# A change to a kernel

A Trainium2 kernel in raw Bass. Each change is traced through the code before it is run; then its result is given, and at the end why.

## The inputs

The reference program's inputs, by name, type and shape:

~~~text
dense_ctx: float32 [512, 16]
ids: int32 [512, 32]
tbl_0: float32 [1250, 32]
tbl_1: float32 [125000, 32]
tbl_2: float32 [125000, 32]
tbl_3: float32 [125000, 32]
tbl_4: float32 [12500, 32]
tbl_5: float32 [12500, 32]
tbl_6: float32 [1250, 32]
tbl_7: float32 [1250, 32]
tbl_8: float32 [125000, 32]
tbl_9: float32 [12500, 32]
tbl_10: float32 [12500, 32]
tbl_11: float32 [125000, 32]
tbl_12: float32 [12500, 32]
tbl_13: float32 [1000, 32]
tbl_14: float32 [125000, 32]
tbl_15: float32 [1000, 32]
tbl_16: float32 [12500, 32]
tbl_17: float32 [125000, 32]
tbl_18: float32 [1000, 32]
tbl_19: float32 [12500, 32]
tbl_20: float32 [1000, 32]
tbl_21: float32 [1000, 32]
tbl_22: float32 [1000, 32]
tbl_23: float32 [1000, 32]
tbl_24: float32 [1250, 32]
tbl_25: float32 [1000, 32]
tbl_26: float32 [1250, 32]
tbl_27: float32 [1000, 32]
tbl_28: float32 [1000, 32]
tbl_29: float32 [1000, 32]
tbl_30: float32 [1250, 32]
tbl_31: float32 [1250, 32]
W_top1: float32 [272, 512]
b_top1: float32 [512]
W_top2: float32 [512, 256]
b_top2: float32 [256]
W_top3: float32 [256, 1]
L0_rec_filter_0: float32 [1, 1024, 128]
L0_rec_filter_1: float32 [1, 4096, 128]
~~~

## The kernel

This version passes the check below.

~~~python
from contextlib import ExitStack
import numpy as np
import concourse.bass as bass
from concourse import mybir
F32 = mybir.dt.float32
F32R = mybir.dt.float32r
I32 = mybir.dt.int32
U32 = mybir.dt.uint32
ALU = mybir.AluOpType
ACT = mybir.ActivationFunctionType
AX = mybir.AxisListType
B, F, D, N, DENSE = 512, 32, 32, 128, 16
TOP1, TOP2 = 512, 256
STACK = 64 + DENSE + 1
TOP_LOADS = 6
P = 128
BT = P // D
GB = 16
DT = P // GB
TILES = B // BT
TG = 4
GROUPS = TILES // TG
COLS = TG * P
KP = 5
SH = P // F
BANK = 512
HB = BANK // N
NK = F // HB
RING = 6
SLOTS = 3
BUFS = 3
LASTK = KP - 1
WHOLE = 1
SPLIT = KP - WHOLE
WARM_UP = 10
FIRST_ROWS = SLOTS * TG
PICKS = {"first": 0, 0: 1, 1: 2, 2: 3, 3: 4, 4: 5}
PICK_ORDER = (4, 0, 1, 2, 3)
W1_LOADS = 4
ACT_BANKS = ((0, 1, 3, 5, 6),) * TG
DVE_BANKS = tuple(tuple(k for k in range(NK) if k not in a) for a in ACT_BANKS)
FOLD = 6
HALVES = 2
def signals(banks, g, u, k):
    if k < 0:
        g, u, k = (g, u - 1, k + NK) if u else (g.plus(-1), TG - 1, k + NK)
    return g.times(sum(map(len, banks)), sum(map(len, banks[:u])) + sum(x <= k for x in banks[u]))
class Group:
    def __init__(self, i, r):
        self.i, self.r = (i if 0 <= r < SLOTS else i + r // SLOTS), r % SLOTS
    def plus(self, n):
        return Group(self.i, self.r + n)
    def times(self, k, add=0):
        return self.i * (SLOTS * k) + (self.r * k + add)
    def uses(self, k):
        return self.i * k + k
def wait(engine, semaphore, value):
    if not isinstance(value, int) or value > 0:
        engine.wait_ge(semaphore, value)
def over_groups(engine, body):
    body(Group(0, 0), 0)
    body(Group(0, 1), 1)
    loops = (GROUPS - 2) // SLOTS - 1
    with engine.Fori(0, loops) as i:
        for r in range(2, 2 + SLOTS):
            body(Group(i, r), None)
    for g in range(2 + SLOTS * loops, GROUPS):
        body(Group(g // SLOTS, g % SLOTS), g)
LAST = Group((GROUPS - 1) // SLOTS, (GROUPS - 1) % SLOTS)
def tower(nc, ids, bounds, copy_of, ones_of_b, picks, table, dense_x, dense_w, w0a, w0b, w1, wt1, wt2, bt2, wt3, y):
    ctx = ExitStack()
    with ctx:
        def sb(name, shape, dt=F32):
            return ctx.enter_context(nc.sbuf_tensor(name, shape, dt))
        def sem(name):
            return ctx.enter_context(nc.semaphore(name))
        et = nc.dram_tensor("et_scratch", [2 * F, B * D], F32, kind="Internal").ap()
        ids_sb = sb("ids_sb", [P, TILES], I32)
        idf = sb("idf", [P, TILES])
        neg = sb("neg", [P, TILES])
        bounds_sb = sb("bounds_sb", [P, 3])
        rows = sb("rows", [P, TILES + TG], U32)
        rows_now = sb("rows_now", [P, SLOTS, TG], U32)
        gat = sb("gat", [P, SLOTS, TG * D])
        es = sb("es", [P, SLOTS, TG, F])
        first = sb("first", [P, COLS])
        second = sb("second", [P, KP, COLS])
        z = sb("z", [P, KP, COLS])
        z_hi = sb("z_hi", [P, KP, COLS], F32R)
        z_lo = sb("z_lo", [P, KP, COLS], F32R)
        copy_sb = sb("copy_sb", [P, 2])
        picks_sb = sb("picks_sb", [P, BT, 2, P + P // 2])
        c_both = sb("c_both", [P, SLOTS, 2 * COLS], F32R)
        w0_sum = sb("w0_sum", [P, KP, N])
        w0_hi = sb("w0_hi", [P, KP, N], F32R)
        w0_lo = sb("w0_lo", [P, KP, N], F32R)
        w1_hi = sb("w1_hi", [P, F, N], F32R)
        w1_lo = sb("w1_lo", [P, F, N], F32R)
        prod = sb("prod", [P, BUFS, F // 2, N, 2])
        csum = sb("csum", [P, SLOTS, N, TG])
        c1_parts = sb("c1_parts", [P, N, TG])
        c1 = sb("c1", [P, SLOTS, N])
        ones_b = sb("ones_b", [P, GB])
        h0 = sb("h0", [P, B])
        dense_x_sb = sb("dense_x_sb", [STACK, B])
        dense_w_sb = sb("dense_w_sb", [STACK, TOP1])
        dense_x_r = sb("dense_x_r", [STACK, B], F32R)
        dense_w_r = sb("dense_w_r", [STACK, TOP1], F32R)
        h0_hi = sb("h0_hi", [P, B], F32R)
        h0_lo = sb("h0_lo", [P, B], F32R)
        h1 = sb("h1", [P, B])
        c1_end = sb("c1_end", [P, TG, N])
        wt1_sb = sb("wt1_sb", [P, 2, TOP1])
        wt1_hi = sb("wt1_hi", [P, 2, TOP1], F32R)
        wt1_lo = sb("wt1_lo", [P, 2, TOP1], F32R)
        wt2_sb = sb("wt2_sb", [P, TOP1 // P, TOP2])
        bt2_sb = sb("bt2_sb", [P, TOP2 // P])
        wt3_sb = sb("wt3_sb", [P, TOP2 // P])
        y_sb = sb("y_sb", [1, B])
        w1_raw, w0_raw = (prod[:, b, :, :, :].rearrange("p a n t -> p (a n t)").rearrange("p (h n) -> p h n", n=N)
                          for b in (2, 1))
        c_hi, c_lo = c_both[:, :, 0:COLS], c_both[:, :, COLS:2 * COLS]
        w0a_sb = w0_raw[:, 0:KP, :]
        w0b_sb = w0_raw[:, KP:2 * KP, :]
        a1_hi, a1_lo = (x[:, 0:TOP1 // P * HB, :].rearrange("p (k h) n -> p k (h n)", h=HB) for x in (w1_hi, w1_lo))
        a2 = second[:, 0:2, :]
        wt2_hi, wt2_lo = (x[:, 0:2, :].rearrange("p a (k n) -> p (a k) n", n=TOP2) for x in (z_hi, z_lo))
        h1_hi, h1_lo = z_hi[:, 3, :], z_lo[:, 3, :]
        ps_y = ctx.enter_context(nc.psum_tensor("ps_y", [P, RING, BANK], F32))
        ps_c = ctx.enter_context(nc.psum_tensor("ps_c", [P, COLS], F32))
        ps_h1 = ctx.enter_context(nc.psum_tensor("ps_h1", [P, B], F32))
        ids_in = sem("ids_in")
        w0_in = sem("w0_in")
        w1_in = [sem(f"w1_in{n}") for n in range(W1_LOADS)]
        top_in = sem("top_in")
        rows_step = sem("rows_step")
        rows_past = sem("rows_past")
        w_ready = sem("w_ready")
        w1_hi_ready = sem("w1_hi_ready")
        w1_lo_ready = sem("w1_lo_ready")
        picks_zeroed = sem("picks_zeroed")
        picks_in = sem("picks_in")
        picked = sem("picked")
        first_copied = sem("first_copied")
        w0_step = sem("w0_step")
        ones_in = sem("ones_in")
        rows_staged = sem("rows_staged")
        pool_passed = sem("pool_passed")
        sp_passed = sem("sp_passed")
        gathered = [sem(f"gathered{s}") for s in range(SLOTS)]
        et_written = sem("et_written")
        pairs_in = [sem(f"pairs_in{k}") for k in range(KP)]
        es_ready = sem("es_ready")
        z_ready = sem("z_ready")
        z_hi_ready = sem("z_hi_ready")
        z_lo_ready = sem("z_lo_ready")
        l0_done = sem("l0_done")
        c_hi_ready = sem("c_hi_ready")
        c_lo_ready = sem("c_lo_ready")
        first_c_hi = sem("first_c_hi")
        first_c_lo = sem("first_c_lo")
        h0_done = sem("h0_done")
        y_ready = sem("y_ready")
        act_scaled = sem("act_scaled")
        dve_scaled = sem("dve_scaled")
        folded = sem("folded")
        reduced = sem("reduced")
        parts_rectified = sem("parts_rectified")
        c1_ready = sem("c1_ready")
        h1_done = sem("h1_done")
        end_rectified = sem("end_rectified")
        h1_hi_ready = sem("h1_hi_ready")
        h1_ready = sem("h1_ready")
        stacked_rest = sem("stacked_rest")
        h1_lo_ready = sem("h1_lo_ready")
        last_h1_lo = sem("last_h1_lo")
        top_hi_ready = sem("top_hi_ready")
        top_lo_ready = sem("top_lo_ready")
        a1_hi_ready = sem("a1_hi_ready")
        a1_lo_ready = sem("a1_lo_ready")
        mm_top = sem("mm_top")
        act_top = sem("act_top")
        y_out = sem("y_out")
        block = ctx.enter_context(nc.Block())
        def buffer_of(g, u):
            return (TG * g.r + u) % BUFS
        def before(g, u, n=1):
            return (g, u - n) if u >= n else (g.plus(-1), u + TG - n)
        def bank_of(g, u, k):
            return (NK * (TG * g.r + u) + k) % RING
        free = [ps_y[:, bank_of(LAST, TG - 1, k), :] for k in range(NK - RING, NK)]
        ps_a1, ps_a2, ps_out = [ps_c[:, :]] + free[:3], free[3:5], free[5]
        early, late = slice(0, GB * (GROUPS - 1)), slice(GB * (GROUPS - 1), B)
        @block.sync
        def _(sp):
            sp.dma_start(ids_sb[:, :], ids).then_inc(ids_in, 16)
            sp.dma_start(bounds_sb[:, :], bounds).then_inc(ids_in, 16)
            def filters(n):
                fields = slice(n * F // W1_LOADS, (n + 1) * F // W1_LOADS)
                sp.dma_start(w1_raw[:, fields, :], w1[:, fields, :]).then_inc(w1_in[n], 16)
            filters(0)
            sp.dma_start(w0a_sb, w0a).then_inc(w0_in, 16)
            sp.dma_start(w0b_sb, w0b).then_inc(w0_in, 16)
            sp.dma_start(copy_sb[:, :], copy_of).then_inc(w0_in, 16)
            sp.wait_ge(picks_zeroed, 1)
            for q in range(BT):
                sp.dma_start(picks_sb[q * F:(q + 1) * F, q, :, :], picks).then_inc(picks_in, 16)
            sp.dma_start(ones_b[:, :], ones_of_b).then_inc(ones_in, 16)
            sp.wait_ge(gathered[0], 16 * TG)
            for n in range(1, W1_LOADS):
                filters(n)
            def stage(g):
                sp.dma_start(rows_now[:, g.r, :], rows[:, bass.ds(g.times(TG), TG)]).then_inc(rows_staged, 16)
            def pairs(g, following=False):
                cols = g.times(COLS)
                sp.wait_ge(gathered[g.r], g.uses(16 * TG))
                sp.sem_inc(sp_passed, 1)
                if following:
                    stage(g.plus(1))
                for copy in range(2):
                    here = et[copy * F:(copy + 1) * F, bass.ds(cols, COLS)].rearrange("f (b c) -> b f c", b=BT)
                    sp.dma_start(here, gat[:, g.r, :]).then_inc(et_written, 16)
                sp.wait_ge(et_written, g.times(32))
                sp.sem_inc(sp_passed, 1)
                wait(sp, z_ready, g.times(KP))
                sp.sem_inc(sp_passed, 1)
                row = B * D
                lead = et[0:1, bass.ds(cols, COLS)]
                def shifted(rows_on, step):
                    return bass.AP(tensor=lead.tensor, offset=lead.offset + rows_on * row,
                                   ap=[[row, F], [step, SH], [1, COLS]])
                sp.dma_start(first[:, :], shifted(0, 0)).then_inc(pairs_in[0], 16)
                for k in range(KP):
                    sp.dma_start(second[:, k, :], shifted(SH * k, row if k < LASTK else 0)).then_inc(pairs_in[k], 16)
            for g in range(1, SLOTS):
                pairs(Group(0, g))
            sp.wait_ge(rows_step, 10)
            sp.wait_ge(rows_past, 1)
            stage(Group(0, SLOTS))
            sp.dma_start(wt1_sb[:, :, :], wt1[0:2 * P, :].rearrange("(k p) n -> p k n", p=P)).then_inc(top_in, 16)
            sp.dma_start(dense_w_sb[:, :], dense_w).then_inc(top_in, 16)
            sp.dma_start(wt2_sb[:, :, :], wt2.rearrange("(k p) n -> p k n", p=P)).then_inc(top_in, 16)
            sp.dma_start(wt3_sb[:, :], wt3).then_inc(top_in, 16)
            sp.dma_start(bt2_sb[:, :], bt2).then_inc(top_in, 16)
            sp.dma_start(dense_x_sb[:, :], dense_x).then_inc(top_in, 16)
            def body(g, number):
                if number is None or number + SLOTS < GROUPS:
                    pairs(g.plus(SLOTS), number is None or number + SLOTS + 1 < GROUPS)
            over_groups(sp, body)
            sp.wait_ge(act_top, 3)
            sp.dma_start(y, y_sb[:, :]).then_inc(y_out, 16)
            sp.wait_ge(y_out, 16)
        @block.gpsimd
        def _(pool):
            def gather(g, tiles):
                if 0 in tiles:
                    pool.wait_ge(es_ready, g.times(1, 1 - SLOTS))
                    wait(pool, et_written, g.times(32, -32 * SLOTS))
                    pool.wait_ge(rows_staged, g.times(16, 16 * (1 - SLOTS)))
                    pool.sem_inc(pool_passed, 1)
                for u in tiles:
                    pool.indirect_dma_start(
                        out=gat[:, g.r, u * D:(u + 1) * D], out_offset=None, in_=table,
                        in_offset=bass.IndirectOffsetOnAxis(ap=rows_now[:, g.r, u:u + 1], axis=0),
                    ).then_inc(gathered[g.r], 16)
            def split_z(g, k):
                pool.wait_ge(z_hi_ready, g.times(SPLIT, k + 1 - WHOLE))
                wait(pool, l0_done, g.times(1))
                nc.gpsimd.tensor_tensor(z_lo[:, k, :], z[:, k, :], z_hi[:, k, :].bitcast(F32),
                                        ALU.subtract).then_inc(z_lo_ready, 1)
            def multiply(g, k):
                pool.wait_ge(pairs_in[k], g.times(32 if k == 0 else 16))
                if k < WHOLE:
                    wait(pool, l0_done, g.times(1))
                else:
                    wait(pool, z_lo_ready, g.times(SPLIT, k + 1 - KP))
                nc.gpsimd.tensor_tensor(z[:, k, :], first[:, :], second[:, k, :], ALU.mult).then_inc(z_ready, 1)
            def fold(g, u):
                last_bank = 2 * FOLD // HB - 1
                pool.wait_ge(act_scaled, signals(ACT_BANKS, g, u, last_bank))
                pool.wait_ge(dve_scaled, signals(DVE_BANKS, g, u, last_bank))
                buf = buffer_of(g, u)
                low, high = prod[:, buf, 0:FOLD // 2, :, :], prod[:, buf, FOLD // 2:FOLD, :, :]
                nc.gpsimd.tensor_tensor(high, high, low, ALU.add).then_inc(folded, 1)
            nc.gpsimd.memset(picks_sb[:, :, :, :], 0.0).then_inc(picks_zeroed, 1)
            pool.wait_ge(rows_step, 5)
            for n in range(FIRST_ROWS):
                pool.indirect_dma_start(
                    out=gat[:, n // TG, n % TG * D:(n % TG + 1) * D], out_offset=None, in_=table,
                    in_offset=bass.IndirectOffsetOnAxis(ap=rows[:, n:n + 1], axis=0),
                ).then_inc(gathered[n // TG], 16)
            Z_AT_FIRST = {0: ((1, 0), (1, 1), (1, 2)), 1: ((1, 3), (1, 4)), 3: ((2, 0),)}
            Z_LO_AT_FIRST = {1: (1,), 2: (2, 3, 4)}
            Z_AT = {0: ((1, 1), (1, 2), (1, 3)), 1: ((1, 4),), 3: ((2, 0),)}
            Z_LO_AT = {1: (1, 2), 2: (3, 4)}
            def body(g, number):
                more = number is None or number + 1 < GROUPS
                for u in range(TG):
                    products = (Z_AT_FIRST if number == 0 else Z_AT).get(u, ())
                    splits = (Z_LO_AT_FIRST if number == 0 else Z_LO_AT).get(u, ()) if more else ()
                    for n in range(max(len(products), len(splits))):
                        if n < len(products) and (number is None or number + products[n][0] < GROUPS):
                            multiply(g.plus(products[n][0]), products[n][1])
                        if n < len(splits):
                            split_z(g.plus(1), splits[n])
                    if u >= 2 and (number is None or number + SLOTS < GROUPS):
                        gather(g.plus(SLOTS), ((0,), (1, 2, 3))[u - 2])
                    fold(g, u)
                    if number == GROUPS - 1 and u < 3:
                        low, whole, high, rounded = remainders[u]
                        pool.wait_ge(top_hi_ready, rounded)
                        nc.gpsimd.tensor_tensor(low, whole, high.bitcast(F32), ALU.subtract).then_inc(top_lo_ready, 1)
            remainders = ((wt1_lo[:, :, :], wt1_sb[:, :, :], wt1_hi[:, :, :], 1), (wt2_lo, wt2_sb[:, :, :], wt2_hi, 4),
                          (h0_lo[:, :], h0[:, :], h0_hi[:, :], 5))
            over_groups(pool, body)
            pool.wait_ge(h1_ready, 1)
            pool.wait_ge(h1_hi_ready, 1)
            nc.gpsimd.tensor_tensor(h1_lo[:, early], h1[:, early], h1_hi[:, early].bitcast(F32),
                                    ALU.subtract).then_inc(h1_lo_ready, 1)
        @block.scalar
        def _(act):
            def split_z(g, k):
                act.wait_ge(z_ready, g.times(KP, k + 1))
                wait(act, l0_done, g.times(1))
                nc.scalar.activation(z_hi[:, k, :], z[:, k, :], ACT.Copy,
                                     scale=copy_sb[:, 0:1] if k == LASTK else 1.0).then_inc(z_hi_ready, 1)
            def rectify_first(tiles, hi_ready):
                act.wait_ge(l0_done, 1)
                cols = slice(tiles.start * P, tiles.stop * P)
                nc.scalar.activation(c_hi[:, 0, cols], ps_c[:, cols], ACT.Relu).then_inc(hi_ready, 1)
            def rectify_hi(g):
                act.wait_ge(l0_done, g.times(1, 1))
                if not isinstance(g.i, int) or g.i > 0:
                    act.wait_ge(h0_done, g.times(1, 1 - SLOTS))
                nc.scalar.activation(c_hi[:, g.r, :], ps_c[:, :], ACT.Relu).then_inc(c_hi_ready, 1)
            def rectify_parts(g):
                act.wait_ge(reduced, g.times(TG * HALVES, TG * HALVES))
                wait(act, c1_ready, g.times(1))
                nc.scalar.activation(c1_parts[:, :, :], csum[:, g.r, :, :], ACT.Relu).then_inc(parts_rectified, 1)
            def round_top(out, whole):
                nc.scalar.activation(out, whole, ACT.Copy).then_inc(top_hi_ready, 1)
            def rectify_end(u):
                act.wait_ge(reduced, LAST.times(TG * HALVES, (u + 1) * HALVES))
                nc.scalar.activation(c1_end[:, u, :], csum[:, LAST.r, :, u], ACT.Relu).then_inc(end_rectified, 1)
            def scale(g, u, k):
                if k == ACT_BANKS[u][0]:
                    if u == 0:
                        act.wait_ge(es_ready, g.times(1, 1))
                    wait(act, reduced, g.times(TG * HALVES, (u + 1 - BUFS) * HALVES))
                act.wait_ge(y_ready, g.times(TG * NK, u * NK + k + 1))
                for j in range(HB):
                    h = HB * k + j
                    last = nc.scalar.activation(prod[:, buffer_of(g, u), h // 2, :, h % 2],
                                                ps_y[:, bank_of(g, u, k), j * N:(j + 1) * N], ACT.Copy,
                                                scale=es[:, g.r, u, h:h + 1])
                last.then_inc(act_scaled, 1)
            def round_w1(banks):
                for k in banks:
                    act.wait_ge(w1_in[k * W1_LOADS // NK], 16)
                    nc.scalar.activation(w1_hi[:, k * HB:(k + 1) * HB, :], w1_raw[:, k * HB:(k + 1) * HB, :],
                                         ACT.Copy).then_inc(w1_hi_ready, 1)
            round_w1((0, 1))
            act.wait_ge(picked, 1)
            nc.scalar.activation(first[:, :], ps_y[:, PICKS["first"], :], ACT.Copy).then_inc(first_copied, 1)
            act.wait_ge(w0_in, 48)
            act.wait_ge(z_ready, 1)
            nc.scalar.activation(z_hi[:, LASTK, :], z[:, LASTK, :], ACT.Copy, scale=copy_sb[:, 0:1]).then_inc(z_hi_ready, SPLIT)
            round_w1((2, 3, 4, 5))
            rectify_first(slice(0, 1), first_c_hi)
            rectify_first(slice(1, TG), c_hi_ready)
            round_w1((6, 7))
            def body(g, number):
                more = number is None or number + 1 < GROUPS
                for u in range(TG):
                    for k in range(NK):
                        if number == 0 and (u, k) == (2, 0):
                            act.wait_ge(w1_lo_ready, NK)
                        if k in ACT_BANKS[u]:
                            scale(g, u, k)
                        for (n, chunk), at in (Z_HI_AT_FIRST if number == 0 else Z_HI_AT).items():
                            if at == (u, k) and (number is None or number + n < GROUPS):
                                split_z(g.plus(n), chunk)
                        if (u, k) == (1, 6) and number != 0:
                            rectify_parts(g.plus(-1))
                        if number == GROUPS - 1 and (u, k) == (0, 4):
                            act.wait_ge(top_in, TOP_LOADS * 16)
                            act.wait_ge(l0_done, GROUPS)
                            round_top(wt1_hi[:, :, :], wt1_sb[:, :, :])
                        if number == GROUPS - 1 and (u, k) == (0, 7):
                            round_top(dense_x_r[:, :], dense_x_sb[:, :])
                        if number == GROUPS - 1 and (u, k) == (1, 2):
                            round_top(dense_w_r[:, :], dense_w_sb[:, :])
                        if number == GROUPS - 1 and (u, k) == (1, 4):
                            round_top(wt2_hi, wt2_sb[:, :, :])
                        if number == GROUPS - 1 and (u, k) == (2, 1):
                            act.wait_ge(h0_done, GROUPS)
                            round_top(h0_hi[:, :], h0[:, :])
                        if number == GROUPS - 1 and (u, k) in ((2, 7), (3, 5)):
                            rectify_end(u - 2)
                        if more and (u, k) == (3, 1):
                            rectify_hi(g.plus(1))
            Z_HI_AT_FIRST = {(1, 1): (0, 5), (1, 2): (0, 7), (1, 3): (1, 1), (1, 4): (1, 5)}
            Z_HI_AT = {(1, 1): (0, 3), (1, 2): (0, 5), (1, 3): (1, 0), (1, 4): (1, 5)}
            over_groups(act, body)
            act.wait_ge(h1_done, GROUPS - 1)
            nc.scalar.activation(h1_hi[:, early], ps_h1[:, early], ACT.Copy).then_inc(h1_hi_ready, 1)
            nc.scalar.activation(h1[:, early], ps_h1[:, early], ACT.Copy).then_inc(h1_ready, 1)
            rectify_end(2)
            rectify_end(3)
            act.wait_ge(h1_done, GROUPS)
            nc.scalar.activation(h1_hi[:, late], ps_h1[:, late], ACT.Copy).then_inc(h1_hi_ready, 1)
            for j in range(TOP1 // P):
                act.wait_ge(mm_top, j + 1)
                nc.scalar.activation(a1_hi[:, j, :], ps_a1[j], ACT.Relu).then_inc(a1_hi_ready, 1)
            for j in range(TOP2 // P):
                act.wait_ge(mm_top, 5 + j)
                nc.scalar.activation(a2[:, j, :], ps_a2[j], ACT.Relu, bias=bt2_sb[:, j:j + 1]).then_inc(act_top, 1)
            act.wait_ge(mm_top, 7)
            nc.scalar.activation(y_sb[:, :], ps_out[0:1, :], ACT.Copy).then_inc(act_top, 1)
        @block.vector
        def _(dve):
            nc.vector.memset(rows[:, TILES:TILES + TG], 0).then_inc(rows_past, 1)
            dve.wait_ge(ids_in, 32)
            for part, at in ((slice(0, FIRST_ROWS), 0), (slice(FIRST_ROWS, TILES), 5)):
                nc.vector.tensor_copy(idf[:, part], ids_sb[:, part]).then_inc(rows_step, 1)
                dve.wait_ge(rows_step, at + 1)
                nc.vector.tensor_scalar(neg[:, part], idf[:, part], 0.0, bounds_sb[:, 1:2], ALU.is_lt,
                                        ALU.mult).then_inc(rows_step, 1)
                dve.wait_ge(rows_step, at + 2)
                nc.vector.tensor_tensor(idf[:, part], idf[:, part], neg[:, part], ALU.add).then_inc(rows_step, 1)
                dve.wait_ge(rows_step, at + 3)
                nc.vector.tensor_scalar(neg[:, part], idf[:, part], 0.0, bounds_sb[:, 0:1], ALU.max,
                                        ALU.min).then_inc(rows_step, 1)
                dve.wait_ge(rows_step, at + 4)
                nc.vector.tensor_scalar(rows[:, part], neg[:, part], bounds_sb[:, 2:3], None, ALU.add).then_inc(rows_step, 1)
            dve.wait_ge(w0_in, 48)
            nc.vector.tensor_tensor(w0_sum[:, :, :], w0a_sb, w0b_sb, ALU.add).then_inc(w0_step, 1)
            dve.wait_ge(w0_step, 1)
            nc.vector.tensor_copy(w0_hi[:, :, :], w0_sum[:, :, :]).then_inc(w0_step, 1)
            dve.wait_ge(w0_step, 2)
            nc.vector.tensor_tensor(w0_lo[:, 0:LASTK, :], w0_sum[:, 0:LASTK, :], w0_hi[:, 0:LASTK, :].bitcast(F32),
                                    ALU.subtract).then_inc(w_ready, 1)
            nc.vector.scalar_tensor_tensor(out=w0_lo[:, LASTK, :], in0=w0_hi[:, LASTK, :].bitcast(F32), scalar=copy_sb[:, 1:2],
                                           in1=w0_sum[:, LASTK, :], op0=ALU.mult, op1=ALU.add).then_inc(w_ready, 1)
            def turn(g):
                dve.wait_ge(gathered[g.r], g.uses(16 * TG))
                nc.vector.transpose(es[:, g.r, :, :], gat[:, g.r, :].rearrange("p (u o d) -> p o u d", u=TG, d=DT)).then_inc(es_ready, 1)
            def multiply_picked(k, place):
                dve.wait_ge(picked, place)
                nc.vector.tensor_tensor(z[:, k, :], first[:, :], ps_y[:, PICKS[k], :], ALU.mult).then_inc(z_ready, 1)
            def rest_first(tiles, lo_ready):
                dve.wait_ge(first_c_hi, 1)
                dve.wait_ge(c_hi_ready, 1)
                cols = slice(tiles.start * P, tiles.stop * P)
                nc.vector.scalar_tensor_tensor(out=c_lo[:, 0, cols], in0=ps_c[:, cols], scalar=0.0,
                                               in1=c_hi[:, 0, cols].bitcast(F32),
                                               op0=ALU.max, op1=ALU.subtract).then_inc(lo_ready, 1)
            def rest_c(g):
                dve.wait_ge(c_hi_ready, g.times(1, 1))
                nc.vector.scalar_tensor_tensor(out=c_lo[:, g.r, :], in0=ps_c[:, :], scalar=0.0, in1=c_hi[:, g.r, :].bitcast(F32),
                                               op0=ALU.max, op1=ALU.subtract).then_inc(c_lo_ready, 1)
            def sum_h0(g):
                dve.wait_ge(c_lo_ready, g.times(1, 1))
                nc.vector.tensor_reduce(
                    h0[:, bass.ds(g.times(GB), GB)],
                    c_both[:, g.r, :].bitcast(F32).rearrange("p (o b d) -> p b o d", b=GB, d=DT),
                    AX.XY, ALU.add).then_inc(h0_done, 1)
            def scale(g, u, k):
                if k == DVE_BANKS[u][0]:
                    if u == 0:
                        dve.wait_ge(es_ready, g.times(1, 1))
                    wait(dve, reduced, g.times(TG * HALVES, (u + 1 - BUFS) * HALVES))
                dve.wait_ge(y_ready, g.times(TG * NK, u * NK + k + 1))
                fields = slice(HB * k, HB * (k + 1))
                pairs = slice(HB // 2 * k, HB // 2 * (k + 1))
                nc.vector.tensor_tensor(
                    prod[:, buffer_of(g, u), pairs, :, :],
                    ps_y[:, bank_of(g, u, k), :].rearrange("p (a n t) -> p a n t", n=N, t=2),
                    es[:, g.r, u, fields].rearrange("p (a t) -> p a t", t=2).unsqueeze(2).to_broadcast([P, HB // 2, N, 2]),
                    ALU.mult).then_inc(dve_scaled, 1)
            def reduce(g, u, half):
                if half == 0:
                    dve.wait_ge(folded, g.times(TG, u + 1))
                    dve.wait_ge(act_scaled, signals(ACT_BANKS, g, u, NK - 1))
                    dve.wait_ge(dve_scaled, signals(DVE_BANKS, g, u, NK - 1))
                maps = slice(half * N // HALVES, (half + 1) * N // HALVES)
                nc.vector.tensor_reduce(csum[:, g.r, maps, u], prod[:, buffer_of(g, u), FOLD // 2:F // 2, maps, :].rearrange("p a n t -> p n a t"),
                                        AX.XY, ALU.add).then_inc(reduced, 1)
            def add_parts(g):
                dve.wait_ge(parts_rectified, g.times(1, 1))
                nc.vector.tensor_reduce(c1[:, g.r, :], c1_parts[:, :, :], AX.X, ALU.add).then_inc(c1_ready, 1)
            def rest_w1(k):
                dve.wait_ge(w1_hi_ready, k + 1)
                part = slice(k * HB, (k + 1) * HB)
                nc.vector.tensor_tensor(w1_lo[:, part, :], w1_raw[:, part, :],
                                        w1_hi[:, part, :].bitcast(F32), ALU.subtract).then_inc(w1_lo_ready, 1)
            rest_w1(0)
            rest_w1(1)
            dve.wait_ge(first_copied, 1)
            for place, k in enumerate(PICK_ORDER):
                multiply_picked(k, place + 2)
                if place in (2, 3):
                    rest_w1(place)
            dve.wait_ge(z_hi_ready, SPLIT)
            nc.vector.tensor_tensor(z_lo[:, LASTK, :], z[:, LASTK, :], z_hi[:, LASTK, :].bitcast(F32),
                                    ALU.subtract).then_inc(z_lo_ready, SPLIT)
            turn(Group(0, 0))
            rest_w1(4)
            rest_w1(5)
            rest_first(slice(0, 1), first_c_lo)
            rest_first(slice(1, TG), c_lo_ready)
            def stack_rest(rounded, whole, at, rows):
                dve.wait_ge(top_hi_ready, at)
                nc.vector.tensor_tensor(rounded[rows, :], whole[rows, :], rounded[rows, :].bitcast(F32),
                                        ALU.subtract).then_inc(stacked_rest, 1)
            def body(g, number):
                more = number is None or number + 1 < GROUPS
                for u in range(TG):
                    for k in range(NK):
                        if number == 0 and u == 0 and k in (0, 3):
                            rest_w1({0: 6, 3: 7}[k])
                        if k in DVE_BANKS[u]:
                            scale(g, u, k)
                        if number == 0 and (u, k) == (1, 2):
                            sum_h0(g)
                        closing = number == GROUPS - 1 and u == 3
                        if k == 2 and closing:
                            reduce(g, 2, 0)
                        elif k == 2 and not (number == 0 and u < 2):
                            reduce(*before(g, u, 2), 1)
                        if (u, k) == (2, 4) and number != 0:
                            add_parts(g.plus(-1))
                        if k == 6 and closing:
                            reduce(g, 2, 1)
                        elif k == 6 and not (number == 0 and u == 0):
                            reduce(*before(g, u), 0)
                        if number == GROUPS - 1 and (u, k) == (2, 7):
                            reduce(g, 1, 1)
                        if number != 0 and (u, k) == (0, 4):
                            sum_h0(g)
                        if number == GROUPS - 1 and (u, k) == (1, 3):
                            stack_rest(dense_x_r, dense_x_sb, 2, slice(32, 32 + DENSE))
                        if number == GROUPS - 1 and (u, k) == (2, 3):
                            stack_rest(dense_w_r, dense_w_sb, 3, slice(64, STACK))
                        if more and (u, k) == (2, 3):
                            turn(g.plus(1))
                        if more and (u, k) == (3, 3):
                            rest_c(g.plus(1))
            over_groups(dve, body)
            for half in range(HALVES):
                reduce(LAST, TG - 1, half)
            dve.wait_ge(h1_hi_ready, 2)
            nc.vector.tensor_tensor(h1_lo[:, late], ps_h1[:, late], h1_hi[:, late].bitcast(F32),
                                    ALU.subtract).then_inc(last_h1_lo, 1)
            for j in range(TOP1 // P):
                dve.wait_ge(a1_hi_ready, j + 1)
                nc.vector.scalar_tensor_tensor(out=a1_lo[:, j, :], in0=ps_a1[j], scalar=0.0, in1=a1_hi[:, j, :].bitcast(F32),
                                               op0=ALU.max, op1=ALU.subtract).then_inc(a1_lo_ready, 1)
        @block.tensor
        def _(pe):
            def layer0(g, k, number=None):
                if k == 0:
                    wait(pe, c_lo_ready, g.times(1))
                if k < WHOLE or (number == 0 and k < LASTK):
                    if number == 0:
                        pe.wait_ge(z_ready, PICK_ORDER.index(k) + 1)
                    else:
                        pe.wait_ge(z_ready, g.times(KP, k + 1))
                    nc.tensor.matmul(ps_c[:, :], w0_sum[:, k, :], z[:, k, :].rearrange("p (b o d) -> p o b d", b=GB, d=DT),
                                     start=(k == 0), stop=False)
                    return
                pe.wait_ge(z_lo_ready, g.times(SPLIT, k + 1 - WHOLE))
                high, low = (x[:, k, :].rearrange("p (b o d) -> p o b d", b=GB, d=DT) for x in (z_hi, z_lo))
                if k == LASTK:
                    nc.tensor.matmul(ps_c[:, :], w0_lo[:, k, :], low, start=False, stop=True).then_inc(l0_done, 1)
                    return
                nc.tensor.matmul(ps_c[:, :], w0_hi[:, k, :], high, start=(k == 0), stop=False)
                nc.tensor.matmul(ps_c[:, :], w0_lo[:, k, :], high, start=False, stop=False)
                nc.tensor.matmul(ps_c[:, :], w0_hi[:, k, :], low, start=False, stop=False)
            def layer1(g, u, k, number, parts=("hi", "lo")):
                if number is None or number > 0 or NK * u + k >= RING:
                    wait(pe, act_scaled, signals(ACT_BANKS, g, u, k - RING))
                    wait(pe, dve_scaled, signals(DVE_BANKS, g, u, k - RING))
                if number == 0 and u == 0:
                    pe.wait_ge(w1_lo_ready, k + 1)
                out = ps_y[:, bank_of(g, u, k), :]
                hi, lo = (x[:, g.r, u * P:(u + 1) * P] for x in (c_hi, c_lo))
                w_hi, w_lo = (x[:, k * HB:(k + 1) * HB, :].rearrange("p h n -> p (h n)") for x in (w1_hi, w1_lo))
                if "hi" in parts:
                    nc.tensor.matmul(out, hi, w_hi, start=True, stop=False)
                    nc.tensor.matmul(out, hi, w_lo, start=False, stop=False)
                if "lo" not in parts:
                    return
                if number == 0 and u == 0 and k == 0:
                    pe.wait_ge(first_c_lo, 1)
                elif k == 0 and u == (1 if number == 0 else 0):
                    pe.wait_ge(c_lo_ready, g.times(1, 1))
                nc.tensor.matmul(out, lo, w_hi, start=False, stop=True).then_inc(y_ready, 1)
            def sum_h1(g):
                pe.wait_ge(c1_ready, g.times(1, 1))
                nc.tensor.matmul(ps_h1[:, bass.ds(g.times(GB), GB)], c1[:, g.r, :], ones_b[:, :],
                                 start=True, stop=True).then_inc(h1_done, 1)
            pe.wait_ge(ones_in, 16)
            pe.wait_ge(w_ready, 2)
            for n in range(WARM_UP):
                nc.tensor.matmul(ps_y[:, 0, :], w0_hi[:, 0, :], w0_hi[:, 0:BANK // N, :].rearrange("p k n -> p (k n)"),
                                 start=True, stop=True)
            pe.wait_ge(picks_in, 16 * BT)
            pe.wait_ge(gathered[0], 16 * TG)
            for load in ("first",) + PICK_ORDER:
                table_of, shift = {"first": (1, 0), LASTK: (1, P // 2)}.get(load) or (0, 16 * load)
                for q in range(BT):
                    last = nc.tensor.matmul(ps_y[:, PICKS[load], q * P:(q + 1) * P], picks_sb[:, q, table_of, shift:shift + P],
                                            gat[:, 0, :], start=True, stop=True)
                last.then_inc(picked, 1)
            for k in range(KP):
                layer0(Group(0, 0), k, 0)
            Z_USED_AT_FIRST = ((1, 1), (1, 6), (2, 2), (2, 5), (2, 7))
            Z_USED_AT = ((0, 6), (1, 6), (2, 1), (2, 4), (2, 6))
            def body(g, number):
                more = number is None or number + 1 < GROUPS
                z_used_at = Z_USED_AT_FIRST if number == 0 else Z_USED_AT
                for u in range(TG):
                    if number == 0 and u == 0:
                        pe.wait_ge(first_c_hi, 1)
                    elif u == (1 if number == 0 else 0):
                        pe.wait_ge(c_hi_ready, g.times(1, 1))
                    for k in range(NK):
                        if number == 0 and u == 0 and k < 2:
                            layer1(g, u, k, number, ("hi",))
                            if k == 1:
                                layer1(g, u, 0, number, ("lo",))
                                layer1(g, u, 1, number, ("lo",))
                        else:
                            layer1(g, u, k, number)
                        if more and (u, k) in z_used_at:
                            layer0(g.plus(1), z_used_at.index((u, k)))
                        if (u, k) == (3, 3) and number != 0:
                            sum_h1(g.plus(-1))
                        if number == GROUPS - 1 and (u, k) == (3, 5):
                            pe.wait_ge(c_lo_ready, GROUPS)
                            pe.wait_ge(top_lo_ready, 3)
                            pe.wait_ge(stacked_rest, 2)
                            top_start(0)
            def top_start(j):
                cols = slice(j * P, (j + 1) * P)
                nc.tensor.matmul(ps_a1[j], dense_w_r[:, cols], dense_x_r[:, :], start=True, stop=False)
                nc.tensor.matmul(ps_a1[j], wt1_hi[:, 0, cols], h0_hi[:, :], start=False, stop=False)
                nc.tensor.matmul(ps_a1[j], wt1_lo[:, 0, cols], h0_hi[:, :], start=False, stop=False)
                nc.tensor.matmul(ps_a1[j], wt1_hi[:, 0, cols], h0_lo[:, :], start=False, stop=False)
            def add_h1(j, columns, weights, values, stop):
                return nc.tensor.matmul(ps_a1[j][:, columns], weights[:, 1, j * P:(j + 1) * P], values[:, columns],
                                        start=False, stop=stop)
            def sum_end(u):
                pe.wait_ge(end_rectified, u + 1)
                return nc.tensor.matmul(ps_h1[:, late], c1_end[:, u, :], ones_b[:, :], start=(u == 0), stop=(u == TG - 1))
            over_groups(pe, body)
            for j in range(1, TOP1 // P):
                pe.wait_ge(act_scaled, signals(ACT_BANKS, LAST, TG - 1, NK - RING + j - 1))
                pe.wait_ge(dve_scaled, signals(DVE_BANKS, LAST, TG - 1, NK - RING + j - 1))
                top_start(j)
            pe.wait_ge(h1_hi_ready, 1)
            for j in range(TOP1 // P):
                add_h1(j, early, wt1_hi, h1_hi, False)
                add_h1(j, early, wt1_lo, h1_hi, False)
            pe.wait_ge(h1_lo_ready, 1)
            for j in range(TOP1 // P):
                add_h1(j, early, wt1_hi, h1_lo, False)
            sum_end(0)
            sum_end(1)
            sum_end(2)
            sum_end(3).then_inc(h1_done, 1)
            pe.wait_ge(h1_hi_ready, 2)
            for j in range(TOP1 // P):
                add_h1(j, late, wt1_hi, h1_hi, False)
                add_h1(j, late, wt1_lo, h1_hi, False)
            pe.wait_ge(last_h1_lo, 1)
            for j in range(TOP1 // P):
                add_h1(j, late, wt1_hi, h1_lo, True).then_inc(mm_top, 1)
            pe.wait_ge(act_scaled, signals(ACT_BANKS, LAST, TG - 1, NK - 1))
            pe.wait_ge(dve_scaled, signals(DVE_BANKS, LAST, TG - 1, NK - 1))
            for k in range(TOP1 // P):
                pe.wait_ge(a1_hi_ready, k + 1)
                for j in range(TOP2 // P):
                    cols = slice(j * P, (j + 1) * P)
                    nc.tensor.matmul(ps_a2[j], wt2_hi[:, k, cols], a1_hi[:, k, :], start=(k == 0), stop=False)
                    nc.tensor.matmul(ps_a2[j], wt2_lo[:, k, cols], a1_hi[:, k, :], start=False, stop=False)
                pe.wait_ge(a1_lo_ready, k + 1)
                for j in range(TOP2 // P):
                    last = nc.tensor.matmul(ps_a2[j], wt2_hi[:, k, j * P:(j + 1) * P], a1_lo[:, k, :],
                                            start=False, stop=(k == TOP1 // P - 1))
                    if k == TOP1 // P - 1:
                        last.then_inc(mm_top, 1)
            for k in range(TOP2 // P):
                pe.wait_ge(act_top, k + 1)
                last = nc.tensor.matmul(ps_out[0:1, :], wt3_sb[:, k:k + 1], a2[:, k, :],
                                        start=(k == 0), stop=(k == TOP2 // P - 1))
            last.then_inc(mm_top, 1)
def filters_by_bank(w1):
    w = w1.reshape(NK, HB, N, N).transpose(2, 0, 1, 3)
    out = np.empty((N, NK, HB * N), w1.dtype)
    for k in range(NK):
        bank = w[:, k]
        if k in DVE_BANKS[0]:
            bank = bank.reshape(N, HB // 2, 2, N).transpose(0, 1, 3, 2)
        out[:, k] = bank.reshape(N, HB * N)
    return out.reshape(N, F, N)
def row_picks():
    step, same = (np.zeros((F, P + P // 2), np.float32) for _ in range(2))
    for p in range(P + P // 2):
        step[(p // SH + p % SH) % F, p] = 1
        same[p // SH % F, p] = 1
    return np.stack([step, same], 1)
def pair_rows():
    a = np.full((F, SH, KP), F * F)
    b = np.full((F, SH, KP), F * F)
    for k in range(KP):
        for s in range(SH):
            dist = SH * k + (s if k < LASTK else 0)
            if k == LASTK and s == SH - 1:
                continue
            for h in range(F):
                m = (h + dist) % F
                if dist < F // 2 or (dist == F // 2 and h < F // 2):
                    a[h, s, k] = F * h + m
                    if dist:
                        b[h, s, k] = F * m + h
    return a.reshape(P, KP), b.reshape(P, KP)
def stacked(rows, last):
    out = np.zeros((STACK, rows.shape[1]), np.float32)
    for at in (0, 32, 64):
        out[at:at + DENSE] = rows
    for at in (0, 64):
        out[at + DENSE] = last
    return out
def kernel(**inputs):
    import concourse.bacc as bacc
    from concourse.bass_utils import run_bass_kernel_spmd
    x = {name: np.asarray(a) for name, a in inputs.items()}
    tables = [x[f"tbl_{f}"] for f in range(F)]
    counts = np.array([t.shape[0] for t in tables])
    bases = np.cumsum(counts) - counts
    rows_a, rows_b = pair_rows()
    w0 = np.concatenate([x["L0_rec_filter_0"][0], np.zeros((1, N), np.float32)])
    arrays = {
        "ids": np.ascontiguousarray(x["ids"].reshape(GROUPS, BT, TG, F).transpose(1, 3, 0, 2).reshape(P, TILES)),
        "bounds": np.tile(np.stack([counts - 1, counts, bases], 1).astype(np.float32), (BT, 1)),
        "copy_of": np.tile(np.array([[0, 0], [1, 0], [0, -1], [0, 0]], np.float32), (F, 1)),
        "ones_of_b": np.kron(np.eye(GB, dtype=np.float32), np.ones((DT, 1), np.float32)),
        "picks": row_picks(),
        "table": np.concatenate(tables),
        "dense_x": stacked(x["dense_ctx"].T, np.ones((1, B), np.float32)),
        "dense_w": stacked(x["W_top1"][2 * P:], x["b_top1"][None, :]),
        "w0a": w0[rows_a],
        "w0b": w0[rows_b],
        "w1": filters_by_bank(x["L0_rec_filter_1"][0]),
        "wt1": x["W_top1"],
        "wt2": x["W_top2"],
        "bt2": np.ascontiguousarray(x["b_top2"].reshape(TOP2 // P, P).T),
        "wt3": np.ascontiguousarray(x["W_top3"].reshape(TOP2 // P, P).T),
    }
    nc = bacc.Bacc("TRN2", target_bir_lowering=False, num_devices=1)
    args = [nc.dram_tensor(n, a.shape, mybir.dt.from_np(a.dtype), kind="ExternalInput").ap() for n, a in arrays.items()]
    y = nc.dram_tensor("y", (1, B), F32, kind="ExternalOutput").ap()
    tower(nc, *args, y)
    r = run_bass_kernel_spmd(nc, [arrays], core_ids=[0])
    return r.results[0]["y"].reshape(B, 1)
~~~

## The check

Each version is built for the chip and then run in the instruction-level simulator with its race detector on. The run must end, and the outputs must be finite and agree with the reference within bounds. A version can fail by a data race, a semaphore race, a deadlock, NaN or inf, wrong values, a read of memory that it has not written, or a refusal by the build. The simulator fills memory that was never written with NaN and refuses most reads of bytes that still belong to an earlier tile. The race detector takes semaphore waits and drains, with what follows from them, as order. Queue order serves between TensorE's matmuls and transposes, except in the row-tile case below; on another engine it does not order a compute instruction's write after an earlier compute instruction's read, whatever the distance. It also counts as data races, when nothing orders them, two engines on one PSUM bank and 32-partition quadrant, reads included; two matmuls from different row tiles of one tiling mode into one bank and quadrant; and two Pool instructions in which different Q7 cores both read or both write the same 16 partitions, the cores being counted from each operand's start partition. A wait on an engine's compute instruction covers its earlier compute instructions. Most reads of SBUF or PSUM bytes last written under another tensor's name are refused, padding included.

## Change 1, to the kernel above

~~~diff
--- before.py
+++ after.py
@@ -30,7 +30,7 @@
 SLOTS = 3
 BUFS = 3
 LASTK = KP - 1
-WHOLE = 1
+WHOLE = 0
 SPLIT = KP - WHOLE
 WARM_UP = 10
 FIRST_ROWS = SLOTS * TG
@@ -275,6 +275,11 @@
                 else:
                     wait(pool, z_lo_ready, g.times(SPLIT, k + 1 - KP))
                 nc.gpsimd.tensor_tensor(z[:, k, :], first[:, :], second[:, k, :], ALU.mult).then_inc(z_ready, 1)
+            def rectify_parts(g):
+                pool.wait_ge(reduced, g.times(TG * HALVES, TG * HALVES))
+                wait(pool, c1_ready, g.times(1))
+                pool.sem_inc(pool_passed, 1)
+                nc.gpsimd.tensor_scalar(c1_parts[:, :, :], csum[:, g.r, :, :], 0.0, None, ALU.max).then_inc(parts_rectified, 1)
             def fold(g, u):
                 last_bank = 2 * FOLD // HB - 1
                 pool.wait_ge(act_scaled, signals(ACT_BANKS, g, u, last_bank))
@@ -289,10 +294,10 @@
                     out=gat[:, n // TG, n % TG * D:(n % TG + 1) * D], out_offset=None, in_=table,
                     in_offset=bass.IndirectOffsetOnAxis(ap=rows[:, n:n + 1], axis=0),
                 ).then_inc(gathered[n // TG], 16)
-            Z_AT_FIRST = {0: ((1, 0), (1, 1), (1, 2)), 1: ((1, 3), (1, 4)), 3: ((2, 0),)}
-            Z_LO_AT_FIRST = {1: (1,), 2: (2, 3, 4)}
-            Z_AT = {0: ((1, 1), (1, 2), (1, 3)), 1: ((1, 4),), 3: ((2, 0),)}
-            Z_LO_AT = {1: (1, 2), 2: (3, 4)}
+            Z_AT_FIRST = {0: ((1, 0), (1, 1), (1, 2)), 1: ((1, 3), (1, 4)), 3: ((2, 0), (2, 1))}
+            Z_LO_AT_FIRST = {1: (0, 1), 2: (2, 3, 4)}
+            Z_AT = {0: ((1, 2), (1, 3)), 1: ((1, 4),), 3: ((2, 0), (2, 1))}
+            Z_LO_AT = {0: (0, 1), 1: (2, 3), 2: (4,)}
             def body(g, number):
                 more = number is None or number + 1 < GROUPS
                 for u in range(TG):
@@ -304,8 +309,10 @@
                         if n < len(splits):
                             split_z(g.plus(1), splits[n])
                     if u >= 2 and (number is None or number + SLOTS < GROUPS):
-                        gather(g.plus(SLOTS), ((0,), (1, 2, 3))[u - 2])
+                        gather(g.plus(SLOTS), ((0, 1), (2, 3))[u - 2])
                     fold(g, u)
+                    if u == 1 and number != 0:
+                        rectify_parts(g.plus(-1))
                     if number == GROUPS - 1 and u < 3:
                         low, whole, high, rounded = remainders[u]
                         pool.wait_ge(top_hi_ready, rounded)
@@ -333,10 +340,6 @@
                 if not isinstance(g.i, int) or g.i > 0:
                     act.wait_ge(h0_done, g.times(1, 1 - SLOTS))
                 nc.scalar.activation(c_hi[:, g.r, :], ps_c[:, :], ACT.Relu).then_inc(c_hi_ready, 1)
-            def rectify_parts(g):
-                act.wait_ge(reduced, g.times(TG * HALVES, TG * HALVES))
-                wait(act, c1_ready, g.times(1))
-                nc.scalar.activation(c1_parts[:, :, :], csum[:, g.r, :, :], ACT.Relu).then_inc(parts_rectified, 1)
             def round_top(out, whole):
                 nc.scalar.activation(out, whole, ACT.Copy).then_inc(top_hi_ready, 1)
             def rectify_end(u):
@@ -380,8 +383,6 @@
                         for (n, chunk), at in (Z_HI_AT_FIRST if number == 0 else Z_HI_AT).items():
                             if at == (u, k) and (number is None or number + n < GROUPS):
                                 split_z(g.plus(n), chunk)
-                        if (u, k) == (1, 6) and number != 0:
-                            rectify_parts(g.plus(-1))
                         if number == GROUPS - 1 and (u, k) == (0, 4):
                             act.wait_ge(top_in, TOP_LOADS * 16)
                             act.wait_ge(l0_done, GROUPS)
@@ -399,8 +400,8 @@
                             rectify_end(u - 2)
                         if more and (u, k) == (3, 1):
                             rectify_hi(g.plus(1))
-            Z_HI_AT_FIRST = {(1, 1): (0, 5), (1, 2): (0, 7), (1, 3): (1, 1), (1, 4): (1, 5)}
-            Z_HI_AT = {(1, 1): (0, 3), (1, 2): (0, 5), (1, 3): (1, 0), (1, 4): (1, 5)}
+            Z_HI_AT_FIRST = {(1, 0): (0, 3), (1, 1): (0, 5), (1, 2): (0, 7), (1, 3): (1, 1), (1, 4): (1, 5), (2, 0): (3, 4), (2, 1): (3, 7)}
+            Z_HI_AT = {(2, 0): (3, 4), (2, 1): (3, 7), (1, 2): (0, 2), (1, 3): (0, 5), (1, 4): (1, 5)}
             over_groups(act, body)
             act.wait_ge(h1_done, GROUPS - 1)
             nc.scalar.activation(h1_hi[:, early], ps_h1[:, early], ACT.Copy).then_inc(h1_hi_ready, 1)
@@ -615,8 +616,8 @@
                 last.then_inc(picked, 1)
             for k in range(KP):
                 layer0(Group(0, 0), k, 0)
-            Z_USED_AT_FIRST = ((1, 1), (1, 6), (2, 2), (2, 5), (2, 7))
-            Z_USED_AT = ((0, 6), (1, 6), (2, 1), (2, 4), (2, 6))
+            Z_USED_AT_FIRST = ((1, 3), (1, 6), (2, 2), (2, 5), (2, 7))
+            Z_USED_AT = ((1, 1), (1, 4), (2, 1), (2, 4), (2, 6))
             def body(g, number):
                 more = number is None or number + 1 < GROUPS
                 z_used_at = Z_USED_AT_FIRST if number == 0 else Z_USED_AT
~~~

### Trace

1. Hunks in order.
 - `WHOLE = 0`: `SPLIT` goes from 4 to 5. Touches every `SPLIT` count on `z_hi_ready` and `z_lo_ready`, and the branches `k < WHOLE` in Pool `multiply` and PE `layer0`.
 - Pool gains `rectify_parts`: reads `csum`, writes `c1_parts`, waits `reduced` and `c1_ready`, increments `pool_passed` and `parts_rectified`.
 - The Pool tables `Z_AT_FIRST`, `Z_LO_AT_FIRST`, `Z_AT`, `Z_LO_AT`: places of multiplies and of `z_lo` splits.
 - Gather halves become `(0, 1)` and `(2, 3)`, and Pool calls `rectify_parts(g.plus(-1))` at `u == 1`.
 - ScalarE loses `rectify_parts`: its definition and its call at (1, 6).
 - `Z_HI_AT_FIRST` and `Z_HI_AT` gain chunk 0 and group g+2 entries.
 - PE `Z_USED_AT_FIRST` and `Z_USED_AT` move.

2. Constants. `TILES` = 512/4 = 128, `GROUPS` = 32, `KP` = 5, `LASTK` = 4. Group g now needs five `z_hi_ready` and five `z_lo_ready` counts. For group 0 ScalarE increments `z_hi_ready` by `SPLIT` = 5, DVE waits 5 and increments `z_lo_ready` by 5, and PE at k = 4 waits `g.times(SPLIT, k + 1 - WHOLE)` = 5. These agree.

3. Steady use of `z`. For g ≥ 1, `layer0` takes the split path for all five chunks, with `start=(k == 0)` on the chunk 0 `w0_hi` matmul. PE then reads `z_hi` and `z_lo`, never `z`. `w0_lo[:, 0:LASTK, :]` already includes chunk 0. So the only readers of `z[:, k]` in such a group are ScalarE's `z_hi` copy and Pool's subtraction.
 `multiply(g, k)` waits `z_lo_ready` at 5g + k − 4. That is the count after chunk k of group g−1 was split: 5(g−1) + k + 1. For g = 2, k = 0 the value is 6. The subtraction itself waited for `z_hi_ready`, so both readers are covered when the previous group is split in this way.

4. Is group 0 split in this way? No: `if k < WHOLE or (number == 0 and k < LASTK)` still sends its chunks 0 to 3 through `nc.tensor.matmul(ps_c[:, :], w0_sum[:, k, :], z[:, k, :]...)`. PE therefore reads `z[:, 0]` to `z[:, 3]` directly. The next writer is Pool's `multiply(Group(0, 1), k)`.
 Before the change, `multiply` for k = 0 executed `wait(pool, l0_done, g.times(1))`, value 1, and Pool's chunks 1 and 2 came after it in program order. `l0_done` is incremented by PE's last group 0 matmul, which covers the earlier ones. With `WHOLE` = 0 the branch `k < WHOLE` is never taken, so that wait no longer exists.

5. What now precedes `multiply(Group(0, 1), 0)`? The Pool body for number 0, u = 0 starts with products (1, 0), (1, 1), (1, 2), and splits for u = 0 are empty. The waits are `pairs_in[0]` ≥ 32 and `z_lo_ready` ≥ 5·1 + 0 + 1 − 5 = 1.
 - `z_lo_ready`: incremented by DVE's subtraction of chunk 4, behind `z_hi_ready` ≥ 5 and the five `multiply_picked`. Those wait `picked` up to 6, which PE increments before it begins `layer0`. ScalarE's copy of chunk 4 waits `z_ready` ≥ 1, `w0_in`, and `picked`. None follows a `layer0` matmul.
 - `pairs_in[0]`: SP's `pairs(Group(0, 1))` waits `gathered[1]`, `et_written` ≥ 32, `z_ready` ≥ 5, all from the Pool gathers, SP's DMAs and DVE's multiplies. The third says `z` was written, not that PE has read it.
 - Earlier Pool waits: `rows_step` ≥ 5 only; the memset and gathers add nothing from PE.

6. Could a later wait in Pool order cover it? `split_z(Group(0, 1), 0)` has `wait(pool, l0_done, g.times(1))`, but it is at u = 1, after the writes. `fold(g, 0)` waits `act_scaled`, which does follow PE, but is called after the three products of u = 0. Thus Pool's writes of `z[:, 0]`, `z[:, 1]` and `z[:, 2]` have no order after PE's group 0 reads. Two engines run independently, as the Trainium skill's architecture page says, and only a semaphore puts an order between them.
 PE's read of `z[:, 0]` starts once `z_ready` ≥ 2. A long DMA delay before Pool's write would be timing, not order. This is a read-then-write race on SBUF.

7. Group 1 chunks 3 and 4 are multiplied at u = 1, after `fold(g, 0)`; its `act_scaled` wait follows `y_ready`, which follows the group 0 `layer0` on PE. Those two close.

8. Moved `rectify_parts`. In body g ≥ 1 Pool waits `reduced` ≥ 8g. The last of these increments is `reduce(g−1, 3, 1)` on DVE at (1, 2), which needs from Pool only work ahead of this call, `fold(g−1, 3)` among it. DVE's `add_parts(g−1)` at (2, 4) waits `parts_rectified` ≥ g. Pool's count is g after this body, so there is no cycle. The next write of `c1_parts` waits `c1_ready`, which closes the overwrite. Both operands are SBUF, fp32 and start at partition 0, and max against 0.0 gives the former Relu.

9. `z_hi` order. ScalarE's body-0 list is chunks 0 to 4 of group 1, then (2, 0) and (2, 1) in u = 3. A later body does chunks 2, 3, 4 of g+1, then chunks 0, 1 of g+2. Chunk order holds. The early split of g+2 waits `l0_done` ≥ g+2; PE finishes `layer0(g+1, 4)` at (2, 6) or (2, 7), before u = 3's ScalarE need. Pool's `z_lo` of chunk 0 comes at u = 0 of the next body, after its `z_hi`. No deadlock is seen.

10. Gather halves. Tile 1 now follows tile 0 under the same `es_ready`, `et_written` and `rows_staged` waits, since `if 0 in tiles` heads the first half. Four gathers per group still arrive, so `16 * TG` stands.

11. Weighing. The counts, the placement tables and the moved rectification hold. The certain fault is the removed `l0_done` wait in front of group 1's first three products, while group 0 still reads `z` whole on PE. The detector works from order, so it should report this whatever the arrival times. It occurs at the start of the first body, before any later place. The forecast is a data race on `z`.

Verdict before the run: it fails with a data race (chance of passing: 4 in 100).

### Result

The version failed with a data race.

~~~text
RaceCondition: Single-core race (core 0)
WRITE(z) without proper synchronization with prior op READ(z) which is PE instruction #35, but this WRITE is only synchronized with PE instructions through #34.
Prior Instruction I-2972 :  PE Matmult wait:S[z_ready]>=2 out=[dt.float32@ps_c_set:[[512, 128], [1, 512]]] in=[dt.float32@z_set:[[2560, 128], [8, 4], [32, 16], [1, 8]], dt.float32@w0_sum_set:[[640, 128], [1, 128]]] start_tensor_calc=True stop_tensor_calc=False tile_size=(128, 128) tile_position=(0, 0) 
Current Instruction I-352 :  PL TensorTensor wait:S[z_lo_ready]>=1 out=[dt.float32@z_set:[[2560, 128], [1, 512]]] in=[dt.float32@first_set:[[512, 128], [1, 512]], dt.float32@second_set:[[2560, 128], [1, 512]]] op=AluOpType.mult  update:S[z_ready]++1
~~~

## Trying a fix

Steps 4 to 6 found it. PE #35, waiting `z_ready` ≥ 2, is the second `w0_sum` matmul of group 0, on chunk 0; Pool's write, waiting `z_lo_ready` ≥ 1, is `multiply(Group(0, 1), 0)`. Pool needs `l0_done` ≥ 1 before that first write.

~~~diff
--- before.py
+++ after.py
@@ -271,8 +271,7 @@
             def multiply(g, k):
                 pool.wait_ge(pairs_in[k], g.times(32 if k == 0 else 16))
-                if k < WHOLE:
-                    wait(pool, l0_done, g.times(1))
-                else:
-                    wait(pool, z_lo_ready, g.times(SPLIT, k + 1 - KP))
+                if k == 0:
+                    pool.wait_ge(l0_done, 1)
+                wait(pool, z_lo_ready, g.times(SPLIT, k + 1 - KP))
                 nc.gpsimd.tensor_tensor(z[:, k, :], first[:, :], second[:, k, :], ALU.mult).then_inc(z_ready, 1)
             def rectify_parts(g):
~~~

`l0_done` reaches 1 with the last group 0 matmul, so all reads of `z` by `layer0` precede Pool's first product, and later products follow that wait. Nothing in group 0's `layer0` needs those products, so no cycle arises. Later groups meet the constant 1 at once and keep their `z_lo_ready` order. The moved rectification and the early group g+2 products could still hide a second fault, but their waits recount cleanly. Chance of passing: 90 in 100.

The patched version passed the check.

The run confirms the race is gone and no second fault shows in the simulator (not run on a chip). It cures the fault, giving up the overlap of Pool's first group 1 product with group 0's `layer0`; no line of the change's intent goes, and no other place needs mending. One slip: "the second `w0_sum` matmul" is the first, since `layer0` runs chunk 0 first.

## Why change 1 failed

The rule is the one in the check, and the Trainium skill's architecture page calls unsynchronised access to one memory a real hazard: a write needs a wait that follows another engine's earlier reads. Before the change `if k < WHOLE:` supplied it for chunk 0, and Pool order covered the rest. Whether a chip would go wrong is unsettled: SP's DMAs would likely delay the write past the reads (not run).

The trace in hindsight. The forecast was right, and steps 4 to 6 decided it. The patched version keeps the placement tables, the gather halves and Pool's `rectify_parts`, so steps 8 to 10 are supported in the simulator, though no run tested those hunks alone. The remark in step 6 that a long DMA delay is timing, not order, also holds. The trace named no second fault, and the run of the patched version showed none.

To carry over. When a constant makes a branch dead, list the waits inside that branch and check who still reads the buffer, above all in a first trip that keeps its own path as group 0 does here.
